# A change to a kernel

A Trainium2 kernel in raw Bass. Each change is traced through the code before it is run; then its result is given, and at the end why.

## The inputs

From the reference program:

~~~python
kernel_name = 'mk_seq_preln_d1_jaxref_r4_292138'
_drawn_inputs = setup_inputs
def setup_inputs(seed: int=0):
    np.random.seed(seed)
    _w = jnp.asarray
    def _L0_attn_setup():
        import jax, jax.numpy as jnp
        import numpy as np
        DIM = 256
        N_HEADS = 16
        HEAD_DIM = DIM // N_HEADS
        D_LATENT = 64
        B, T = (1, 1024)
        key = jax.random.key(seed)
        ks = jax.random.split(key, 6)
        s = 0.02
        return {'x': jax.random.normal(ks[0], (B, T, DIM), dtype=jnp.float32), 'W_DKV': jax.random.normal(ks[1], (DIM, D_LATENT), dtype=jnp.float32) * s, 'W_UK': jax.random.normal(ks[2], (D_LATENT, DIM), dtype=jnp.float32) * s, 'W_UV': jax.random.normal(ks[3], (D_LATENT, DIM), dtype=jnp.float32) * s, 'W_UQ': jax.random.normal(ks[4], (DIM, DIM), dtype=jnp.float32) * s, 'W_O': jax.random.normal(ks[5], (DIM, DIM), dtype=jnp.float32) * s}
    _L0_attn_in = _L0_attn_setup()
    def _L0_ffn_setup():
        import jax, jax.numpy as jnp
        import numpy as np
        D_MODEL = 256
        D_FF = 512
        NUM_EXPERTS = 8
        TOP_K = 2
        BATCH, SEQ = (2, 512)
        key = jax.random.key(seed)
        ks = jax.random.split(key, 5)
        s = 0.02
        x = jax.random.normal(ks[0], (BATCH, SEQ, D_MODEL), jnp.float32)
        Wr = jax.random.normal(ks[1], (D_MODEL, NUM_EXPERTS), jnp.float32) * s
        temp = jnp.ones((1,), jnp.float32)
        W1 = jax.random.normal(ks[2], (NUM_EXPERTS, D_MODEL, 2 * D_FF), jnp.float32) * s
        b1 = jnp.zeros((NUM_EXPERTS, 2 * D_FF), jnp.float32)
        W2 = jax.random.normal(ks[3], (NUM_EXPERTS, D_FF, D_MODEL), jnp.float32) * s
        b2 = jnp.zeros((NUM_EXPERTS, D_MODEL), jnp.float32)
        return {'x': x, 'Wr': Wr, 'temp': temp, 'W1': W1, 'b1': b1, 'W2': W2, 'b2': b2}
    _L0_ffn_in = _L0_ffn_setup()
    _d = {'L0_attn_x': _L0_attn_in['x'], 'L0_attn_W_DKV': _L0_attn_in['W_DKV'], 'L0_attn_W_UK': _L0_attn_in['W_UK'], 'L0_attn_W_UV': _L0_attn_in['W_UV'], 'L0_attn_W_UQ': _L0_attn_in['W_UQ'], 'L0_attn_W_O': _L0_attn_in['W_O'], 'L0_ffn_Wr': _L0_ffn_in['Wr'], 'L0_ffn_temp': _L0_ffn_in['temp'], 'L0_ffn_W1': _L0_ffn_in['W1'], 'L0_ffn_b1': _L0_ffn_in['b1'], 'L0_ffn_W2': _L0_ffn_in['W2'], 'L0_ffn_b2': _L0_ffn_in['b2']}
    _x0 = _d['L0_attn_x']
    _d['L0_attn_x'] = jax.random.normal(jax.random.fold_in(jax.random.key(seed), 1), (4, 1024, 256), dtype=_x0.dtype)
    del _x0
    return _d
def setup_inputs(seed=0):
    import zlib
    import numpy as np
    out = dict(_drawn_inputs(seed))
    spreads = {'L0_ffn_b1': (0.0, 0.8), 'L0_ffn_b2': (0.0, 0.8)}
    factors = {'L0_attn_W_DKV': 8.0,
     'L0_attn_W_UK': 8.0,
     'L0_attn_W_UV': 8.0,
     'L0_attn_W_UQ': 8.0,
     'L0_attn_W_O': 8.0,
     'L0_ffn_W1': 3.029,
     'L0_ffn_W2': 3.007}
    for name, (base, spread) in spreads.items():
        noise = np.random.default_rng([zlib.crc32(name.encode()), seed]).standard_normal(out[name].shape)
        drawn = base * np.exp(spread * noise) if base else spread * noise
        out[name] = jnp.asarray(drawn.astype(out[name].dtype))
    for name, factor in factors.items():
        out[name] = (out[name] * factor).astype(out[name].dtype)
    return out
~~~

## The kernel

This version passes the check below. Parts that the changes do not touch are left out, as marked.

~~~python
from contextlib import ExitStack
# ... lines 2 to 7 stand in the diff
ACT = mybir.ActivationFunctionType
AX = mybir.AxisListType
P = 128
BATCH, SEQ, D = 4, 1024, 256
NTOK = BATCH * SEQ
DC = D // P
LAT = 64
HEADS, HD = 16, 16
QUAD = 4
NQUAD = BATCH * HEADS // QUAD
CHUNK = 512
NCHUNK = NTOK // CHUNK
TPC = CHUNK // P
QT = SEQ // P
EPS = 1e-5
# ... lines 23 to 29 stand in the diff
MAXROWS = STACK + PARTS
MASKED = -3.0e38
def project_phase(nc, dram, x, w_dkv, w_uk, w_uv, w_uq):
    with ExitStack() as ctx:
        def sb(name, shape, dt=F32):
            return ctx.enter_context(nc.sbuf_tensor(name, shape, dt))
        def ps(name, shape, dt=F32):
            return ctx.enter_context(nc.psum_tensor(name, shape, dt))
        def sem(name):
            return ctx.enter_context(nc.semaphore(name))
        def pair(make, name, *rest):
            return [make(f"{name}{p}", *rest) for p in range(2)]
        ident = sb("a_ident", [P, P])
# ... lines 43 to 48 left out
        x_in = pair(sb, "a_x", [P, TPC, D])
# ... lines 50 to 59 left out
        part = [pair(sb, f"a_part_{qk}", [P, DC, PARTS, CHUNK], BF16) for qk in "qk"]
# ... lines 61 to 65 left out
        w_in = sem("a_w_in")
# ... lines 67 to 90 left out
        def steps(eng, step):
            with eng.Fori(0, NCHUNK // 2 - 1) as it:
                for c in range(2):
                    step(it * 2 + c, c, NCHUNK)
            for c in range(2):
                step(NCHUNK - 2 + c, c, 1 - c)
# ... lines 97 to 100 left out
            def load(n, c):
                sp.dma_start(x_in[c][:], x[bass.ds(n * CHUNK, CHUNK), :].rearrange(
                    "(t p) d -> p t d", p=P)).then_inc(x_ok[c], 16)
# ... lines 104 to 236 left out
        def _(pe):
# ... lines 238 to 246 left out
            def step(n, c, left):
# ... lines 248 to 251 left out
                last.then_inc(ckv_ps_ok, 1)
# ... lines 253 to 257 left out
                last.then_inc(qk_ps_ok[0], 1)
# ... lines 259 to 262 left out
                for m in range(DC):
                    last = nc.tensor.matmul(qk_ps[1][:, m, :], wuk_rh[:, m * P:(m + 1) * P], ckvT[:],
                                            start=True, stop=True)
                last.then_inc(qk_ps_ok[1], 1)
                if left >= 1:
                    pe.wait_ge(xnT_ok, n + 2)
                for t in range(TPC):
                    last = nc.tensor.matmul(tv_ps[:, t * D:(t + 1) * D], ckvT[:, t * P:(t + 1) * P], wuv[:],
                                            start=True, stop=True)
                last.then_inc(v_ps_ok, 1)
            pe.wait_ge(ident_ok, 1)
            turn(0, 0)
            pe.wait_ge(w_in, 64)
            pe.wait_ge(w_order_ok, DC * DC + DC)
            steps(pe, step)
HALF = 512
PER_HALF = HALF // P
UNITS = QT + PER_HALF
# ... lines 281 to 283 left out
def prob_unit(u):
    j, half = PROB_BLOCKS[u]
    first = max(0, j * P - half * HALF)
    return j, half, first, HALF - first, j >= half * PER_HALF
def max_unit(u):
    i, half = MAX_BLOCKS[u]
    width = min(HALF, (i + 1) * P - half * HALF)
    return i, half, width, i < (half + 1) * PER_HALF
def block_at(k):
# ... lines 293 to 299 stand in the diff
    LEAD = UNITS + 4
    COMBINE_STEPS = 5
    TURN = 2
    TOTAL = NQUAD * UNITS
    LAG = 2
# ... lines 305 to 310 stand in the diff
    max_items = []
    for unit in range(TOTAL + TURN + 1):
        if turned_at(unit) is not None:
            max_items.append(("turn", turned_at(unit)))
        if unit < TOTAL:
            max_items += [("score", unit * QUAD + h) for h in range(QUAD)]
    place = {item: k for k, item in enumerate(max_items)}
    with ExitStack() as ctx:
        def sb(name, shape, dt=F32):
            return ctx.enter_context(nc.sbuf_tensor(name, shape, dt))
        def ps(name, shape, dt=F32):
            return ctx.enter_context(nc.psum_tensor(name, shape, dt))
        def sem(name):
            return ctx.enter_context(nc.semaphore(name))
        def several(make, n, name, *rest):
            return [make(f"{name}{p}", *rest) for p in range(n)]
        ident = sb("b_ident", [P, P], BF16)
# ... lines 328 to 333 left out
        neg_max = several(sb, 2, "b_neg_max", [P, 2, QUAD, QT])
        max_part = sb("b_max_part", [P, PARTS, HT], BF16)
# ... lines 336 to 341 stand in the diff
        const0 = sem("b_const0")
        const_ok = sem("b_const_ok")
# ... lines 344 to 352 left out
        rows_ok = sem("b_rows_ok")
        rows_in = several(sem, RING, "b_rows_in")
        prob_sc_ok = sem("b_prob_sc_ok")
        prob_ok = sem("b_prob_ok")
        causal_ok = sem("b_causal_ok")
# ... lines 358 to 363 stand in the diff
            return max_ps[place["turn", g] % NM][0:PARTS * HT, 0:P // 2].bitcast(BF16)
        @block.sync
        def _(sp):
            def load(g):
                b, w = divmod(g, RING)
                if g >= RING:
                    sp.wait_ge(prob_sc_ok, PER_QUAD * (g - RING + 1))
                c, first = divmod(w * QUAD, P // HD)
                for stack, parts, reverse in ((q_st[w], dram["q_parts"], False), (k_st[w], dram["k_parts"], True)):
                    rows = parts[c].rearrange("g (r h) n -> (g r) h n", r=HD)
                    for to, part, n in RUNS:
                        start = (PARTS - n if reverse else part) * HD
                        sp.dma_start(stack[to:to + n * HD, :, :],
                                     rows[start:start + n * HD, first:first + QUAD, b * SEQ:(b + 1) * SEQ]).then_inc(
                            stack_ok[w], 16)
                if g >= 2:
                    sp.wait_ge(v_aug_ok, g - 1)
                sp.dma_start(v_in[g % 2][:], dram["v"].rearrange("(b t p) d -> b p t d", b=BATCH, p=P)[
                    b, :, :, w * QUAD * HD:(w + 1) * QUAD * HD]).then_inc(v_in_ok[g % 2], 16)
            def store(g):
                sp.wait_ge(acc_out[1], g + 1)
# ... lines 385 to 399 stand in the diff
                    for n in range(PARTS):
                        sp.dma_start(q_st[w][STACK + n:STACK + n + 1, :, :].rearrange("o h (t n) -> o (h t) n", n=P),
                                     max_rows[(g - 1) % 2][n * HT:(n + 1) * HT, :]).then_inc(rows_in[w], 16)
                if g >= 2:
# ... lines 404 to 409 stand in the diff
                nc.gpsimd.memset(tile[:], 0.0).then_inc(const0, 1)
            pool.wait_ge(const0, 2)
            nc.gpsimd.affine_select(out=ident[:], in_=ident[:], compare_op=ALU.not_equal, fill=1.0, base=0,
# ... lines 413 to 418 left out
            def v_copy(g):
                pool.wait_ge(v_in_ok[g % 2], 16 * (g // 2 + 1))
                if g >= 2:
# ... lines 422 to 427 stand in the diff
                if u == PER_HALF and g + 1 < NQUAD:
                    v_copy(g + 1)
                for n in range(unit * QUAD, (unit + 1) * QUAD):
                    if prob_unit(block_at(n)[0] % UNITS)[4]:
                        pool.wait_ge(prob_ok, n + 1)
# ... lines 433 to 438 stand in the diff
                halves = neg_max[g % 2]
                both = halves[:, 0, :, PER_HALF:QT]
                whole = halves[:, 0, :, :].rearrange("p h t -> p (h t)")
                if step == 0:
# ... lines 443 to 449 left out
                elif step == 2:
                    dve.wait_ge(chain, 4 * g + 2)
                    nc.vector.tensor_tensor(max_rest[:], whole, max_part[:, 0, :], ALU.subtract).then_inc(chain, 1)
# ... lines 453 to 455 left out
                elif step == 4:
                    dve.wait_ge(chain, 4 * g + 4)
                    nc.vector.tensor_tensor(max_part[:, 2, :], max_rest[:], max_part[:, 1, :],
                                            ALU.subtract).then_inc(max_part_ok, 1)
            for unit in range(TOTAL):
                g = unit // UNITS
                for n in range(unit * QUAD, (unit + 1) * QUAD):
                    block, h = block_at(n)
                    i, half, width, diagonal = max_unit(block % UNITS)
# ... lines 465 to 508 left out
        def _(pe):
# ... lines 510 to 543 left out
            def products(unit):
                g, u = divmod(unit, UNITS)
                j, half, first, width, diagonal = prob_unit(u)
# ... lines 547 to 553 left out
                else:
                    pe.wait_ge(prob_ok, index_of(unit, QUAD - 1) + 1)
# ... lines 556 to 562 left out
            def max_rows_transposed(g):
                pe.wait_ge(max_part_ok, g + 1)
                bank_free(("turn", g))
                nc.tensor.transpose(turned_ps(g), max_part[:].rearrange("p a n -> p (a n)"), ident[:]).then_inc(
                    rows_ps_ok, 1)
            pe.wait_ge(const_ok, 2)
            for unit in range(TOTAL + LEAD + LAG):
                if turned_at(unit) is not None:
                    max_rows_transposed(turned_at(unit))
                for n in range(unit * QUAD, (unit + 1) * QUAD):
                    if unit < TOTAL:
                        max_scores(n)
                    if 0 <= unit - LEAD < TOTAL:
                        prob_scores(n - LEAD * QUAD)
                if unit - LEAD - LAG >= 0:
                    products(unit - LEAD - LAG)
BT = SEQ // P
# ... lines 580 to 604 stand in the diff
    with ExitStack() as ctx:
        def sb(name, shape, dt=F32):
            return ctx.enter_context(nc.sbuf_tensor(name, shape, dt))
        def ps(name, shape, dt=F32):
            return ctx.enter_context(nc.psum_tensor(name, shape, dt))
        def sem(name):
            return ctx.enter_context(nc.semaphore(name))
# ... lines 612 to 621 left out
        x_in = sb("c_x_in", [P, BT, D])
# ... lines 623 to 646 left out
        slot = pair(sb, "r_slot", [P, TOP, BT], I32)
# ... lines 648 to 651 left out
        before = sb("r_before", [P, P], BF16)
# ... lines 653 to 660 left out
        pad_row = sb("r_pad_row", [P, ROW])
        pad_slot_f = sb("r_pad_slot_f", [P, EXPERTS])
        pad_slot = sb("r_pad_slot", [1, EXPERTS], I32)
        filled = sb("r_filled", [P, EXPERTS])
# ... lines 665 to 674 stand in the diff
        router_ps = ps("c_router_ps", [P, 3, EXPERTS * BT])
# ... lines 676 to 690 left out
        step = sem("c_step")
# ... lines 692 to 711 left out
        def _(sp):
            def load(b):
                if b:
                    sp.wait_ge(inv_den_ok, b)
                sp.dma_start(den_in[:], dram["den"][b * HEADS:(b + 1) * HEADS, :].rearrange(
                    "h (t n) -> (h t) n", n=P)).then_inc(den_in_ok, 16)
                if b:
                    sp.wait_ge(proj_ok, b * PAIRS)
                context = dram["ctx"].rearrange("g (q s) n -> s (g q) n", s=2)[0]
                sp.dma_start(heads[:], context[b * D:(b + 1) * D, :].rearrange("(c p) n -> p c n", p=P)).then_inc(
                    ctx_in_ok, 16)
                if b:
                    sp.wait_ge(x2_ok, b * PAIRS)
                if b == 0:
                    sp.dma_start(wo[:], w_o.rearrange("(c p) n -> p c n", p=P)).then_inc(small_in, 16)
                    sp.dma_start(wr[:], w_r.rearrange("(c p) n -> p c n", p=P)).then_inc(small_in, 16)
                    sp.dma_start(temp_in[:], temp.rearrange("(o n) -> o n", o=1).to_broadcast([P, 1])).then_inc(
                        small_in, 16)
                sp.dma_start(x_in[:], x[b * SEQ:(b + 1) * SEQ, :].rearrange("(t p) d -> p t d", p=P)).then_inc(
                    x_in_ok, 16)
            load(0)
# ... lines 733 to 740 stand in the diff
                            [P, b_dram[n].shape[1]])).then_inc(loaded, 16)
# ... lines 742 to 745 left out
            sp.dma_start(out[NTOK:OUT_ROWS, :], pad_row[:, 0:D]).then_inc(spare_st, 16)
            for n in range(SPARE):
                first = EXPERTS * REGION + n * P
                sp.dma_start(dram["rows"][first:first + P, :], pad_row[:]).then_inc(spare_st, 16)
            sp.wait_ge(pad_slot_ok, 1)
            for e in range(EXPERTS):
                first = sp.value_load(pad_slot[0:1, e:e + 1], min_val=0, max_val=EXPERTS * REGION - P)
                sp.dma_start(dram["rows"][bass.ds(first, P), :], pad_row[:]).then_inc(spare_st, 16)
            sp.wait_ge(spare_st, 16 * (1 + SPARE + EXPERTS))
            sp.wait_ge(x2_st, 16 * BATCH)
        @block.gpsimd
        def _(pool):
# ... lines 758 to 765 left out
            nc.gpsimd.memset(ident[:], 0.0).then_inc(zeroed, 1)
# ... lines 767 to 769 left out
            nc.gpsimd.affine_select(out=ident[:], in_=ident[:], compare_op=ALU.not_equal, fill=1.0, base=0,
                                    pattern=[[-1, P]], channel_multiplier=1).then_inc(const_ok, 1)
            nc.gpsimd.affine_select(out=before[:], in_=before[:], compare_op=ALU.is_gt, fill=0.0, base=0,
# ... lines 773 to 779 stand in the diff
            nc.gpsimd.iota(pad_row[:, ROW_ID:ROW].bitcast(I32), [[0, 1]], base=NTOK,
                           channel_multiplier=1).then_inc(pad_row_ok, 1)
            def scatter(b, k, row, done):
                pool.wait_ge(slot_ok, TOP * b + k + 1)
                for t in range(BT):
                    to = bass.IndirectOffsetOnAxis(ap=slot[b % 2][:, k, t:t + 1], axis=0)
                    nc.gpsimd.indirect_dma_start(out=dram["rows"], out_offset=to, in_=row[:, t, :],
                                                 in_offset=None).then_inc(done, 16)
            for b in range(BATCH):
# ... lines 789 to 791 left out
                nc.gpsimd.tensor_copy(second_row[:, :, ROW_W], second_weight[b % 2][:]).then_inc(second_ok, 1)
                nc.gpsimd.tensor_copy(second_row[:, :, ROW_ID].bitcast(I32), token_id[b % 2][:]).then_inc(second_ok, 1)
# ... lines 794 to 800 left out
        def _(dve):
            done = [0]
            def then(ins):
                done[0] += 1
                ins.then_inc(step, 1)
                dve.wait_ge(step, done[0])
            def wide(ap, n=EXPERTS):
                return ap.unsqueeze(2).to_broadcast([P, ap.shape[1], n])
# ... lines 809 to 813 left out
            def normalise(b):
                dve.wait_ge(ctx_in_ok, 16 * (b + 1))
                for k in range(SPREADS):
# ... lines 817 to 819 left out
                    nc.vector.tensor_tensor(half, half, spread_ps[n % 2][:], ALU.mult).then_inc(heads_ok, 1)
# ... lines 821 to 841 left out
            def layer_norm(b):
# ... lines 843 to 849 left out
                for t in range(BT):
                    last = nc.vector.tensor_scalar(first_row[b % 2][:, t, 0:D], x2[:, t, :], mean_var[:, t, 0:1],
                                                   rstd[:, t:t + 1], ALU.subtract, ALU.mult)
                    if t % 2:
                        last.then_inc(xn_ok, 1)
            def route(b):
# ... lines 856 to 871 left out
                nc.vector.tensor_tensor(gap[:], top[1][:], top[0][:], ALU.subtract).then_inc(gap_ok, 1)
# ... lines 873 to 890 left out
                for k in range(TOP):
                    then(nc.vector.tensor_tensor(picked[:], one_hot[k][:], place[:].rearrange("p e t -> p t e"),
                                                 ALU.mult))
                    then(nc.vector.tensor_reduce(slot_f[:], picked[:], AX.X, ALU.add))
                    nc.vector.tensor_copy(slot[b % 2][:, k, :], slot_f[:]).then_inc(slot_ok, 1)
            def tables():
                then(nc.vector.tensor_tensor(pad_slot_f[:], region[:], start[:], ALU.add))
# ... lines 898 to 915 stand in the diff
                                                    in1=tile_f[0:1, :], op0=ALU.mult, op1=ALU.add))
# ... lines 917 to 939 left out
        def _(act):
# ... lines 941 to 944 left out
            for b in range(BATCH):
                for t in range(PAIRS):
                    act.wait_ge(xnT_ps_ok, b * PAIRS + t + 1)
                    nc.scalar.activation(xnT[t % 2][:].rearrange("p t c n -> p (t c n)"), xnT_ps[:],
                                         ACT.Copy).then_inc(xnT_ok, 1)
# ... lines 950 to 955 left out
                nc.scalar.activation(second_row[:, :, 0:D], first_row[b % 2][:, :, 0:D],
                                     ACT.Copy).then_inc(copy_ok, 1)
        @block.tensor
        def _(pe):
# ... lines 960 to 969 left out
            def project(b, t):
# ... lines 971 to 978 left out
                last.then_inc(proj_ok, 1)
            def normal_turned(b, t):
# ... lines 981 to 984 left out
                for i in range(2):
                    for c in range(DC):
                        last = nc.tensor.transpose(xnT_ps[:, (i * DC + c) * P:(i * DC + c + 1) * P],
                                                   first_row[b % 2][:, 2 * t + i, c * P:(c + 1) * P], ident[:])
                last.then_inc(xnT_ps_ok, 1)
            def router(b, t):
                pe.wait_ge(xnT_ok, b * PAIRS + t + 1)
                if t == 0 and b:
                    pe.wait_ge(slot_ok, TOP * b)
                for i in range(2):
                    for c in range(DC):
                        last = nc.tensor.matmul(logit_ps[:, 2 * t + i, :], xnT[t % 2][:, i, c, :], wr[:, c, :],
                                                start=(c == 0), stop=(c == DC - 1))
                if t == PAIRS - 1:
                    last.then_inc(logit_ps_ok, 1)
# ... lines 1000 to 1012 left out
            for b in range(BATCH):
# ... lines 1014 to 1018 left out
                for t in range(PAIRS + 1):
                    if t < PAIRS:
                        normal_turned(b, t)
# ... lines 1022 to 1028 stand in the diff
        def ps(name, shape, dt=F32):
            return ctx.enter_context(nc.psum_tensor(name, shape, dt))
        def sem(name):
# ... lines 1032 to 1044 stand in the diff
        a_ps = [ps(f"e_a_ps{n}", [P, FF]) for n in range(2)]
        g_ps = [ps(f"e_g_ps{n}", [P, FF]) for n in range(2)]
        hiddenT_ps = ps("e_hiddenT_ps", [P, FF])
# ... lines 1048 to 1053 stand in the diff
        g_sum_ok = sem("e_g_sum_ok")
        a_sum_ok = sem("e_a_sum_ok")
        y_sum_ok = sem("e_y_sum_ok")
# ... lines 1057 to 1062 stand in the diff
        y_ok = sem("e_y_ok")
# ... lines 1064 to 1077 stand in the diff
                return (n - back) // B
# ... lines 1079 to 1101 stand in the diff
                    in_offset=None, compute_op=ALU.add).then_inc(added, 16)
                pool.wait_ge(added, (n + 1) * 16)
                pool.sem_inc(landed, 1)
            for n in range(SLOT_LEAD):
                add(n, n)
            with pool.Fori(0, LOOPS) as it:
                for c in range(SLOT_LEAD, SLOT_LEAD + U):
                    add(it * U + c, c)
# ... lines 1110 to 1119 stand in the diff
            def bias_of(expert, layer, first, width):
                return bias[layer][:, bass.ds(expert, 1), first:first + width].rearrange("p e n -> p (e n)")
            def gated(n, c):
                expert = expert_of(n)
# ... lines 1124 to 1126 left out
                dve.wait_ge(a_ok, n + 1)
                nc.vector.tensor_tensor(hidden[c % 2][:], a_ps[c % 2][:], bias_of(expert, 0, 0, FF),
                                        ALU.add).then_inc(a_sum_ok, 1)
                dve.wait_ge(a_sum_ok, n + 1)
# ... lines 1131 to 1169 stand in the diff
                pe.wait_ge(rows_ok[c % B], (cycle(n, c) + 1) * 16)
                if not isinstance(n, int) or n >= 1:
                    pe.wait_ge(rowsT_ok, n)
                for d in range(DC):
                    last = nc.tensor.transpose(rowsT_ps[:, d * P:(d + 1) * P], rows[c % B][:, d * P:(d + 1) * P],
                                               ident[:])
                last.then_inc(rowsT_ps_ok, 1)
# ... lines 1177 to 1189 stand in the diff
                for f in range(FC):
                    last = nc.tensor.transpose(hiddenT_ps[:, f * P:(f + 1) * P], hidden[c % 2][:, f * P:(f + 1) * P],
# ... lines 1192 to 1203 stand in the diff
                    rows_turned(n + 1, c + 1)
                if value is None or n < SLOT_TILES:
                    up(n, c, expert_of(n))
                if value is None or n >= 2:
                    down(n - 2, c - 2, expert_of(n - 2))
# ... lines 1209 to 1216 stand in the diff
        "k_parts": nc.dram_tensor("k_parts", [DC, PARTS, P, NTOK], BF16).ap(),
# ... lines 1218 to 1233 stand in the diff
    import numpy as _np
    import concourse.bacc as _bacc
# ... lines 1236 to 1246 left out
~~~

## The check

Each version is built for the chip and then run in the instruction-level simulator with its race detector on. The run must end, and the outputs must be finite and agree with the reference within bounds. A version can fail by a data race, a semaphore race, a deadlock, NaN or inf, wrong values, a read of memory that it has not written, or a refusal by the build. The simulator fills memory that was never written with NaN and refuses most reads of bytes that still belong to an earlier tile.

## Change 1, to the kernel above

~~~diff
--- before.py
+++ after.py
@@ -2,6 +2,7 @@
 import concourse.bass as bass
 from concourse import mybir
 F32 = mybir.dt.float32
+F32R = mybir.dt.float32r
 BF16 = mybir.dt.bfloat16
 I32 = mybir.dt.int32
 ALU = mybir.AluOpType
@@ -23,7 +24,11 @@
 SCALE = HD ** -0.5
 EXPERTS, TOP, FF = 8, 2, 512
 FC = FF // P
-FC_EARLY = 3
+W1_COLS = DC * 2 * FF
+W_COLS = W1_COLS + FC * D
+W_RING = 4
+PIECE = 256
+PIECES = W_COLS // PIECE
 PARTS = 3
 RUNS = [(0, 0, 3), (3 * HD, 0, 2), (5 * HD, 0, 1)]
 STACK = 6 * HD
@@ -293,7 +298,7 @@
     return k // (2 * QUAD) * 2 + k % 2, k % (2 * QUAD) // 2
 def index_of(unit, h):
     return unit // 2 * 2 * QUAD + 2 * h + unit % 2
-def attention_phase(nc, dram, w1, w1_sb, w2, w2_early, loaded):
+def attention_phase(nc, dram, w1, w2):
     RING = 4
     NM, NS = 3, 3
     NP = 16
@@ -305,6 +310,8 @@
     PER_QUAD = UNITS * QUAD
     HT = QUAD * QT
     DIAGONALS = QUAD * QT
+    SPLIT_UNITS = TOTAL // EXPERTS
+    SPLIT_FIRST = 8
     def turned_at(unit):
         g, u = divmod(unit - TURN, UNITS)
         return g - 1 if u == 0 and 1 <= g <= NQUAD else None
@@ -336,6 +343,9 @@
         max_rest = sb("b_max_rest", [P, HT])
         max_rows = several(sb, 2, "b_max_rows", [PARTS * HT, P], BF16)
         ctx_out = several(sb, 2, "b_ctx_out", [P, SEQ])
+        w_raw = sb("b_w_raw", [P, W_COLS])
+        w_hi = sb("b_w_hi", [P, W_COLS], F32R)
+        w_lo = sb("b_w_lo", [P, W_COLS], F32R)
         max_ps = several(ps, NM, "b_max_ps", [P, HALF])
         prob_ps = several(ps, NS, "b_prob_ps", [P, HALF])
         acc_ps = several(ps, 2, "b_acc_ps", [P, HALF])
@@ -358,6 +368,10 @@
         pv_ok = sem("b_pv_ok")
         acc_out = several(sem, 2, "b_acc_out")
         ctx_st = several(sem, 2, "b_ctx_st")
+        raw_ok = sem("b_raw_ok")
+        hi_ok = sem("b_hi_ok")
+        lo_ok = sem("b_lo_ok")
+        split_st = sem("b_split_st")
         block = ctx.enter_context(nc.Block())
         LOADS = 2 * len(RUNS)
         def turned_ps(g):
@@ -385,15 +399,26 @@
                 sp.dma_start(dram["ctx"][g], ctx_out[g % 2][:]).then_inc(ctx_st[g % 2], 16)
                 sp.dma_start(dram["den"][g * QUAD:(g + 1) * QUAD, :],
                              ctx_out[g % 2][1:P:2 * HD, :]).then_inc(ctx_st[g % 2], 16)
+            def load_raw(e):
+                sp.dma_start(w_raw[:, 0:W1_COLS].rearrange("p (c n) -> p c n", c=DC),
+                             w1[e].rearrange("(c p) n -> p c n", p=P)).then_inc(raw_ok, 16)
+                sp.dma_start(w_raw[:, W1_COLS:W_COLS].rearrange("p (f n) -> p f n", f=FC),
+                             w2[e].rearrange("(f p) n -> p f n", p=P)).then_inc(raw_ok, 16)
+            def store_split(e):
+                sp.dma_start(dram["w_hi"][e], w_hi[:].bitcast(F32)).then_inc(split_st, 16)
+                sp.dma_start(dram["w_lo"][e], w_lo[:].bitcast(F32)).then_inc(split_st, 16)
             load(0)
             for g in range(NQUAD + 2):
                 if g + 1 < NQUAD:
                     load(g + 1)
-                if g < EXPERTS:
-                    sp.dma_start(w1_sb[:, g, :, :], w1[g].rearrange("(c p) n -> p c n", p=P)).then_inc(loaded, 16)
-                elif g < EXPERTS + FC_EARLY:
-                    f = g - EXPERTS
-                    sp.dma_start(w2_early[f][:], w2.rearrange("e (f p) n -> f p e n", p=P)[f]).then_inc(loaded, 16)
+                if g == 0:
+                    load_raw(0)
+                if g >= 3 and g % 2 == 1:
+                    e = (g - 3) // 2
+                    sp.wait_ge(lo_ok, PIECES * (e + 1))
+                    store_split(e)
+                    if e + 1 < EXPERTS:
+                        load_raw(e + 1)
                 if 0 <= g - 1 < NQUAD:
                     w = (g - 1) % RING
                     sp.wait_ge(rows_ok, g)
@@ -404,6 +429,7 @@
                     store(g - 2)
             for p in range(2):
                 sp.wait_ge(ctx_st[p], 32 * (NQUAD // 2))
+            sp.wait_ge(split_st, 32 * EXPERTS)
         @block.gpsimd
         def _(pool):
             for n, tile in enumerate((ident, mask_max)):
@@ -422,6 +448,16 @@
                     pool.wait_ge(pv_ok, UNITS * (g - 1))
                 nc.gpsimd.tensor_copy(v_aug[g % 2][:, :, :, :, 0], v_in[g % 2][:].rearrange(
                     "p t (h r) -> p t h r", h=QUAD)).then_inc(v_aug_ok, 1)
+            def split(e, k):
+                cols = slice(k * PIECE, (k + 1) * PIECE)
+                if k == 0:
+                    pool.wait_ge(raw_ok, 32 * (e + 1))
+                    if e:
+                        pool.wait_ge(split_st, 32 * e)
+                nc.gpsimd.tensor_copy(w_hi[:, cols], w_raw[:, cols]).then_inc(hi_ok, 1)
+                pool.wait_ge(hi_ok, e * PIECES + k + 1)
+                nc.gpsimd.tensor_tensor(w_lo[:, cols], w_raw[:, cols], w_hi[:, cols].bitcast(F32),
+                                        ALU.subtract).then_inc(lo_ok, 1)
             v_copy(0)
             for unit in range(TOTAL):
                 g, u = divmod(unit, UNITS)
@@ -433,6 +469,9 @@
                         nc.gpsimd.affine_select(out=prob[n % NP][:, 0:P], in_=prob[n % NP][:, 0:P],
                                                 compare_op=ALU.is_ge, fill=0.0, base=0, pattern=[[1, P]],
                                                 channel_multiplier=-1).then_inc(causal_ok, 1)
+                e, k = divmod(unit, SPLIT_UNITS)
+                if SPLIT_FIRST <= k < SPLIT_FIRST + PIECES:
+                    split(e, k - SPLIT_FIRST)
         @block.vector
         def _(dve):
             def combine(g, step):
@@ -580,25 +619,30 @@
 REGION = NTOK + P
 ROW_W, ROW_ID, ROW = D, D + 1, D + 2
 SLOT_TILES = (TOP * NTOK + EXPERTS * (P - 1)) // P
-ROW_BUFS = 5
-SLOT_UNROLL = 2 * ROW_BUFS
-SLOT_LEAD = 2 + (SLOT_TILES - 2) % SLOT_UNROLL
-SPARE = SLOT_TILES + 1 - TOP * NTOK // P
+ROW_BUFS = 6
+SLOT_UNROLL = ROW_BUFS
+SLOT_LEAD = 3 + (SLOT_TILES - 3) % SLOT_UNROLL
+AHEAD = 2
+TABLE = SLOT_TILES + AHEAD
+SPARE = TABLE - TOP * NTOK // P
 OUT_ROWS = NTOK + P
-def mixed_phase(nc, dram, x, w_o, w_r, temp, b_dram, w2, w1_sb, w2_early, loaded, out):
+def mixed_phase(nc, dram, x, w_o, w_r, temp, b_dram, out):
     with ExitStack() as ctx:
         def sb(name, shape, dt=F32):
             return ctx.enter_context(nc.sbuf_tensor(name, shape, dt))
-        tile_expert = sb("m_tile_expert", [1, SLOT_TILES + 1], I32)
-        tile_row = sb("m_tile_row", [1, SLOT_TILES + 1], I32)
+        tile_expert = sb("m_tile_expert", [1, TABLE], I32)
+        tile_row = sb("m_tile_row", [1, TABLE], I32)
+        tiles_done = sb("m_tiles_done", [1, EXPERTS], I32)
+        loaded = ctx.enter_context(nc.semaphore("m_loaded"))
+        w_in = ctx.enter_context(nc.semaphore("m_w_in"))
         ident = sb("m_ident", [P, P])
+        w_ring = [sb(f"m_w_{part}", [P, W_RING, W_COLS], F32R) for part in ("hi", "lo")]
         bias = [sb("m_b1", [P, EXPERTS, 2 * FF]), sb("m_b2", [P, EXPERTS, D])]
-        w2_sb = w2_early + [sb(f"m_w2_{f}", [P, EXPERTS, D]) for f in range(FC_EARLY, FC)]
-        weights = (w1_sb, w2_sb, bias, loaded)
-        route_phase(nc, dram, x, w_o, w_r, temp, b_dram, w2, weights, ident, tile_expert, tile_row, out)
-        expert_phase(nc, dram, weights, ident, tile_expert, tile_row, out)
-def route_phase(nc, dram, x, w_o, w_r, temp, b_dram, w2, weights, ident, tile_expert, tile_row, out):
-    _, w2_sb, bias, loaded = weights
+        weights = (w_ring, bias, loaded, w_in)
+        route_phase(nc, dram, x, w_o, w_r, temp, b_dram, weights, ident, tile_expert, tile_row, tiles_done, out)
+        expert_phase(nc, dram, weights, ident, tile_expert, tile_row, tiles_done, out)
+def route_phase(nc, dram, x, w_o, w_r, temp, b_dram, weights, ident, tile_expert, tile_row, tiles_done, out):
+    w_ring, bias, loaded, w_in = weights
     BIG = 3.0e38
     PAIRS = BT // 2
     SPREADS = DC * SEQ // CHUNK
@@ -665,10 +709,10 @@
         tiles = sb("r_tiles", [P, EXPERTS])
         tiles_end = sb("r_tiles_end", [P, EXPERTS])
         jump = sb("r_jump", [P, EXPERTS])
-        tile_index = sb("r_tile_index", [P, SLOT_TILES + 1])
-        passed = x_in[:].rearrange("p t d -> p (t d)")[:, 0:(SLOT_TILES + 1) * EXPERTS].rearrange(
+        tile_index = sb("r_tile_index", [P, TABLE])
+        passed = x_in[:].rearrange("p t d -> p (t d)")[:, 0:TABLE * EXPERTS].rearrange(
             "p (n e) -> p n e", e=EXPERTS)
-        tile_f = sb("r_tile_f", [P, SLOT_TILES + 1])
+        tile_f = sb("r_tile_f", [P, TABLE])
         spread_ps = pair(ps, "c_spread_ps", [P, CHUNK])
         proj_ps = [ps(f"c_proj_ps{n}", [P, 2, D]) for n in range(PAIRS)]
         xnT_ps = ps("c_xnT_ps", [P, 2 * D])
@@ -733,8 +777,8 @@
             for b in range(BATCH):
                 if b + 1 < BATCH:
                     load(b + 1)
-                for f in range(FC_EARLY, FC) if b == 0 else ():
-                    sp.dma_start(w2_sb[f][:], w2.rearrange("e (f p) n -> f p e n", p=P)[f]).then_inc(loaded, 16)
+                for part, of in zip(w_ring, (dram["w_hi"], dram["w_lo"])):
+                    sp.dma_start(part[:, b, :].bitcast(F32), of[b]).then_inc(w_in, 16)
                 for e in range(b * EXPERTS // BATCH, (b + 1) * EXPERTS // BATCH):
                     for n in range(2):
                         sp.dma_start(bias[n][:, e, :], b_dram[n][e:e + 1, :].to_broadcast(
@@ -773,7 +817,7 @@
                                     pattern=[[1, P]], channel_multiplier=-1).then_inc(const_ok, 1)
             for tile, pattern, base0, by in ((order, [[0, BT], [-1, EXPERTS]], EXPERTS, 0),
                                              (token_f, [[P, BT]], 0, 1),
-                                             (tile_index, [[1, SLOT_TILES + 1]], 0, 0),
+                                             (tile_index, [[1, TABLE]], 0, 0),
                                              (region, [[REGION, EXPERTS]], 0, 0)):
                 nc.gpsimd.iota(tile[:], pattern, base=base0, channel_multiplier=by,
                                allow_small_or_imprecise_dtypes=True).then_inc(const_ok, 1)
@@ -898,18 +942,19 @@
                 nc.vector.tensor_copy(pad_slot[:], pad_slot_f[0:1, :]).then_inc(pad_slot_ok, 1)
                 then(nc.vector.tensor_scalar(filled[:], start[:], 1.0 / P, None, ALU.mult))
                 then(nc.vector.tensor_tensor(passed, filled[:].unsqueeze(1).to_broadcast(
-                    [P, SLOT_TILES + 1, EXPERTS]), wide(tile_index[:]), ALU.is_gt))
+                    [P, TABLE, EXPERTS]), wide(tile_index[:]), ALU.is_gt))
                 then(nc.vector.tensor_reduce(tiles[:], passed.rearrange("p n e -> p e n"), AX.X, ALU.add))
                 then(nc.vector.tensor_tensor_scan(tiles_end[:], ones_row[:, 0:EXPERTS], tiles[:], 0.0, ALU.mult,
                                                   ALU.add))
+                nc.vector.tensor_copy(tiles_done[:], tiles_end[0:1, :])
                 then(nc.vector.tensor_scalar(jump[:], tiles[:], -float(P), float(REGION), ALU.mult, ALU.add))
                 then(nc.vector.tensor_tensor(passed, wide(tile_index[:]),
-                                             tiles_end[:].unsqueeze(1).to_broadcast([P, SLOT_TILES + 1, EXPERTS]),
+                                             tiles_end[:].unsqueeze(1).to_broadcast([P, TABLE, EXPERTS]),
                                              ALU.is_ge))
                 then(nc.vector.tensor_reduce(tile_f[:], passed, AX.X, ALU.add))
                 then(nc.vector.tensor_scalar(tile_expert[:], tile_f[0:1, :], float(EXPERTS - 1), None, ALU.min))
                 then(nc.vector.tensor_tensor(passed, passed,
-                                             jump[:].unsqueeze(1).to_broadcast([P, SLOT_TILES + 1, EXPERTS]),
+                                             jump[:].unsqueeze(1).to_broadcast([P, TABLE, EXPERTS]),
                                              ALU.mult))
                 then(nc.vector.tensor_reduce(tile_f[:], passed, AX.X, ALU.add))
                 then(nc.vector.scalar_tensor_tensor(out=tile_row[:], in0=tile_index[0:1, :], scalar=float(P),
@@ -1022,7 +1067,7 @@
                     if t:
                         router(b, t - 1)
                 counts(b)
-def expert_phase(nc, dram, weights, ident, tile_expert, tile_row, out):
+def expert_phase(nc, dram, weights, ident, tile_expert, tile_row, tiles_done, out):
     with ExitStack() as ctx:
         def sb(name, shape, dt=F32):
             return ctx.enter_context(nc.sbuf_tensor(name, shape, dt))
@@ -1032,13 +1077,13 @@
             return ctx.enter_context(nc.semaphore(name))
         U, B = SLOT_UNROLL, ROW_BUFS
         LOOPS = (SLOT_TILES - SLOT_LEAD) // U
-        w1_sb, w2_sb, bias, loaded = weights
+        (w_hi, w_lo), bias, loaded, w_in = weights
         rows = [sb(f"e_rows{n}", [P, ROW]) for n in range(B)]
-        rowsT = [sb(f"e_rowsT{n}", [P, D]) for n in range(2)]
+        rowsT = [[sb(f"e_rowsT_{part}{n}", [P, D], F32R) for n in range(2)] for part in ("hi", "lo")]
         g_sum = [sb(f"e_g_sum{n}", [P, FF]) for n in range(2)]
         gate = [sb(f"e_gate{n}", [P, FF]) for n in range(2)]
         hidden = [sb(f"e_hidden{n}", [P, FF]) for n in range(2)]
-        hiddenT = [sb(f"e_hiddenT{n}", [P, FF]) for n in range(2)]
+        hiddenT = [[sb(f"e_hiddenT_{part}{n}", [P, FF], F32R) for n in range(2)] for part in ("hi", "lo")]
         token = [sb(f"e_token{n}", [P, 1], I32) for n in range(B)]
         y = [sb(f"e_y{n}", [P, D]) for n in range(B)]
         rowsT_ps = ps("e_rowsT_ps", [P, D])
@@ -1048,6 +1093,7 @@
         y_ps = [ps(f"e_y_ps{n}", [P, D]) for n in range(2)]
         rows_ok = [sem(f"e_rows_ok{n}") for n in range(B)]
         rowsT_ps_ok = sem("e_rowsT_ps_ok")
+        rowsT_hi_ok = sem("e_rowsT_hi_ok")
         rowsT_ok = sem("e_rowsT_ok")
         g_ok = sem("e_g_ok")
         a_ok = sem("e_a_ok")
@@ -1057,6 +1103,7 @@
         gate_ok = sem("e_gate_ok")
         hidden_ok = sem("e_hidden_ok")
         hiddenT_ps_ok = sem("e_hiddenT_ps_ok")
+        hiddenT_hi_ok = sem("e_hiddenT_hi_ok")
         hiddenT_ok = sem("e_hiddenT_ok")
         y_ps_ok = sem("e_y_ps_ok")
         token_ok = sem("e_token_ok")
@@ -1064,14 +1111,15 @@
         turn = sem("e_turn")
         added = sem("e_added")
         landed = sem("e_landed")
+        w_ready = sem("e_w_ready")
         block = ctx.enter_context(nc.Block())
-        def steps(eng, step):
+        def steps(eng, step, tail):
             for n in range(SLOT_LEAD):
                 step(n, n, n)
             with eng.Fori(0, LOOPS) as it:
                 for t in range(SLOT_LEAD, SLOT_LEAD + U):
                     step(it * U + t, t, None)
-            for n in range(SLOT_TILES, SLOT_TILES + 2):
+            for n in range(SLOT_TILES, SLOT_TILES + tail):
                 step(n, n, n)
         def cycle(n, c, back=0):
             if isinstance(n, int):
@@ -1079,23 +1127,23 @@
             return (n - c) // B + (c - back) // B
         @block.sync
         def _(sp):
-            def load(n, c):
-                row = sp.value_load(tile_row[0:1, n:n + 1] if isinstance(n, int) else tile_row[0:1, bass.ds(n, 1)],
-                                    min_val=0, max_val=EXPERTS * REGION + (SPARE - 1) * P)
-                sp.dma_start(rows[c % B][:], dram["rows"][bass.ds(row, P), :]).then_inc(rows_ok[c % B], 16)
-            for n in range(SLOT_LEAD + 1):
-                if n >= B:
-                    sp.wait_ge(y_ok, n + 1)
-                load(n, n)
-            with sp.Fori(0, LOOPS) as it:
-                for c in range(SLOT_LEAD, SLOT_LEAD + U):
-                    sp.wait_ge(y_ok, it * U + c + 2)
-                    load(it * U + c + 1, c + 1)
+            sp.wait_ge(w_in, 32 * W_RING)
+            sp.sem_inc(w_ready, W_RING)
+            for e in range(W_RING, EXPERTS):
+                done = sp.value_load(tiles_done[0:1, e - W_RING:e - W_RING + 1], min_val=0, max_val=SLOT_TILES)
+                sp.wait_ge(y_ok, done + B)
+                for part, of in ((w_hi, dram["w_hi"]), (w_lo, dram["w_lo"])):
+                    sp.dma_start(part[:, e % W_RING, :].bitcast(F32), of[e]).then_inc(w_in, 16)
+                sp.wait_ge(w_in, 32 * (e + 1))
+                sp.sem_inc(w_ready, 1)
         @block.gpsimd
         def _(pool):
             pool.sem_inc(landed, B)
             def add(n, c):
                 pool.wait_ge(y_ok, n + 1 + B)
+                pool.sem_inc(turn, 1)
+                nc.gpsimd.tensor_copy(token[c % B][:], rows[c % B][:, ROW_ID:ROW].bitcast(I32)).then_inc(token_ok, 1)
+                pool.wait_ge(token_ok, n + 1 + B)
                 pool.sem_inc(turn, 1)
                 nc.gpsimd.indirect_dma_start(
                     out=out, out_offset=bass.IndirectOffsetOnAxis(ap=token[c % B][:], axis=0), in_=y[c % B][:],
@@ -1110,10 +1158,12 @@
         @block.vector
         def _(dve):
             dve.sem_inc(y_ok, B)
-            dve.wait_ge(loaded, 16 * (3 * EXPERTS + FC))
-            def rows_turned(n, c):
-                dve.wait_ge(rowsT_ps_ok, n + 1)
-                nc.vector.tensor_copy(rowsT[c % 2][:], rowsT_ps[:]).then_inc(rowsT_ok, 1)
+            dve.sem_inc(token_ok, B)
+            dve.wait_ge(loaded, 16 * 2 * EXPERTS)
+            def rows_rest(n, c):
+                dve.wait_ge(rowsT_hi_ok, n + 1)
+                nc.vector.tensor_tensor(rowsT[1][c % 2][:], rowsT_ps[:], rowsT[0][c % 2][:].bitcast(F32),
+                                        ALU.subtract).then_inc(rowsT_ok, 1)
             def expert_of(n):
                 return dve.value_load(tile_expert[0:1, n:n + 1] if isinstance(n, int) else
                                       tile_expert[0:1, bass.ds(n, 1)], min_val=0, max_val=EXPERTS - 1)
@@ -1131,39 +1181,66 @@
                 dve.wait_ge(gate_ok, n + 1)
                 nc.vector.tensor_tensor(hidden[c % 2][:], hidden[c % 2][:], gate[c % 2][:],
                                         ALU.mult).then_inc(hidden_ok, 1)
-            def weighted(n, c):
+            def hidden_rest(n, c):
+                dve.wait_ge(hiddenT_hi_ok, n + 1)
+                nc.vector.tensor_tensor(hiddenT[1][c % 2][:], hiddenT_ps[:], hiddenT[0][c % 2][:].bitcast(F32),
+                                        ALU.subtract).then_inc(hiddenT_ok, 1)
+            def biased(n, c):
                 expert = expert_of(n)
                 dve.wait_ge(landed, n + 1)
                 dve.wait_ge(y_ps_ok, n + 1)
                 nc.vector.tensor_tensor(y[c % B][:], y_ps[c % 2][:], bias_of(expert, 1, 0, D),
                                         ALU.add).then_inc(y_sum_ok, 1)
-                nc.vector.tensor_copy(token[c % B][:], rows[c % B][:, ROW_ID:ROW].bitcast(I32)).then_inc(token_ok, 1)
-                dve.wait_ge(y_sum_ok, n + 1)
-                nc.vector.tensor_scalar(y[c % B][:], y[c % B][:], rows[c % B][:, ROW_W:ROW_W + 1], None,
-                                        ALU.mult).then_inc(y_ok, 1)
             def step(n, c, value):
+                if value is None or 3 <= n < SLOT_TILES + 3:
+                    biased(n - 3, c - 3)
+                if value is None or 2 <= n < SLOT_TILES + 2:
+                    hidden_rest(n - 2, c - 2)
                 if value is None or n + 1 < SLOT_TILES:
-                    rows_turned(n + 1, c + 1)
+                    rows_rest(n + 1, c + 1)
                 if value is None or n < SLOT_TILES:
                     gated(n, c)
-                if value is None or n >= 2:
-                    weighted(n - 2, c - 2)
-            rows_turned(0, 0)
-            steps(dve, step)
+            rows_rest(0, 0)
+            steps(dve, step, 3)
         @block.scalar
         def _(act):
+            def load(n, c):
+                act.wait_ge(token_ok, n + 1)
+                row = act.value_load(tile_row[0:1, n:n + 1] if isinstance(n, int) else tile_row[0:1, bass.ds(n, 1)],
+                                     min_val=0, max_val=EXPERTS * REGION + (SPARE - 1) * P)
+                act.dma_start(rows[c % B][:], dram["rows"][bass.ds(row, P), :]).then_inc(rows_ok[c % B], 16)
+            def rows_high(n, c):
+                act.wait_ge(rowsT_ps_ok, n + 1)
+                if not isinstance(n, int) or n >= 2:
+                    act.wait_ge(a_ok, n - 1)
+                nc.scalar.activation(rowsT[0][c % 2][:], rowsT_ps[:], ACT.Copy).then_inc(rowsT_hi_ok, 1)
             def silu(n, c):
                 act.wait_ge(g_sum_ok, n + 1)
                 nc.scalar.activation(gate[c % 2][:], g_sum[c % 2][:], ACT.Silu).then_inc(gate_ok, 1)
-            def hidden_turned(n, c):
+            def hidden_high(n, c):
                 act.wait_ge(hiddenT_ps_ok, n + 1)
-                nc.scalar.activation(hiddenT[c % 2][:], hiddenT_ps[:], ACT.Copy).then_inc(hiddenT_ok, 1)
+                if not isinstance(n, int) or n >= 2:
+                    act.wait_ge(y_ps_ok, n - 1)
+                nc.scalar.activation(hiddenT[0][c % 2][:], hiddenT_ps[:], ACT.Copy).then_inc(hiddenT_hi_ok, 1)
+            def weighted(n, c):
+                act.wait_ge(y_sum_ok, n + 1)
+                nc.scalar.activation(y[c % B][:], y[c % B][:], ACT.Copy,
+                                     scale=rows[c % B][:, ROW_W:ROW_W + 1]).then_inc(y_ok, 1)
             def step(n, c, value):
+                if value is None or 2 <= n < SLOT_TILES + 2:
+                    hidden_high(n - 2, c - 2)
+                if value is None or n + 1 < SLOT_TILES:
+                    rows_high(n + 1, c + 1)
+                if value is None or 3 <= n < SLOT_TILES + 3:
+                    weighted(n - 3, c - 3)
+                if value is None or n + AHEAD < TABLE:
+                    load(n + AHEAD, c + AHEAD)
                 if value is None or n < SLOT_TILES:
                     silu(n, c)
-                if value is None or 1 <= n <= SLOT_TILES:
-                    hidden_turned(n - 1, c - 1)
-            steps(act, step)
+            for n in range(AHEAD):
+                load(n, n)
+            rows_high(0, 0)
+            steps(act, step, 3)
         @block.tensor
         def _(pe):
             def rows_turned(n, c):
@@ -1177,13 +1254,23 @@
             def expert_of(n):
                 return pe.value_load(tile_expert[0:1, n:n + 1] if isinstance(n, int) else
                                      tile_expert[0:1, bass.ds(n, 1)], min_val=0, max_val=EXPERTS - 1)
+            def moving(part, slot, first, width):
+                return part[:, bass.ds(slot, 1), first:first + width].rearrange("p e n -> p (e n)")
             def up(n, c, expert):
+                slot = expert % W_RING
+                pe.wait_ge(w_ready, expert + 1)
                 pe.wait_ge(rowsT_ok, n + 1)
+                x_hi, x_lo = rowsT[0][c % 2], rowsT[1][c % 2]
                 for out_ps, first, done in ((g_ps[c % 2], FF, g_ok), (a_ps[c % 2], 0, a_ok)):
                     for d in range(DC):
-                        last = nc.tensor.matmul(out_ps[:], rowsT[c % 2][:, d * P:(d + 1) * P],
-                                                w1_sb[:, bass.ds(expert, 1), d, first:first + FF].rearrange(
-                                                    "p e n -> p (e n)"), start=(d == 0), stop=(d == DC - 1))
+                        at = d * 2 * FF + first
+                        chunk = slice(d * P, (d + 1) * P)
+                        nc.tensor.matmul(out_ps[:], x_hi[:, chunk], moving(w_hi, slot, at, FF),
+                                         start=(d == 0), stop=False)
+                        nc.tensor.matmul(out_ps[:], x_hi[:, chunk], moving(w_lo, slot, at, FF),
+                                         start=False, stop=False)
+                        last = nc.tensor.matmul(out_ps[:], x_lo[:, chunk], moving(w_hi, slot, at, FF),
+                                                start=False, stop=(d == DC - 1))
                     last.then_inc(done, 1)
             def hidden_turned(n, c):
                 pe.wait_ge(hidden_ok, n + 1)
@@ -1192,12 +1279,20 @@
                                                ident[:])
                 last.then_inc(hiddenT_ps_ok, 1)
             def down(n, c, expert):
-                pe.wait_ge(y_ok, n - 1 + B)
+                slot = expert % W_RING
+                if not isinstance(n, int) or n >= 2:
+                    pe.wait_ge(y_sum_ok, n - 1)
                 pe.wait_ge(hiddenT_ok, n + 1)
+                h_hi, h_lo = hiddenT[0][c % 2], hiddenT[1][c % 2]
                 for f in range(FC):
-                    last = nc.tensor.matmul(y_ps[c % 2][:], hiddenT[c % 2][:, f * P:(f + 1) * P],
-                                            w2_sb[f][:, bass.ds(expert, 1), :].rearrange("p e n -> p (e n)"),
-                                            start=(f == 0), stop=(f == FC - 1))
+                    at = W1_COLS + f * D
+                    chunk = slice(f * P, (f + 1) * P)
+                    nc.tensor.matmul(y_ps[c % 2][:], h_hi[:, chunk], moving(w_hi, slot, at, D),
+                                     start=(f == 0), stop=False)
+                    nc.tensor.matmul(y_ps[c % 2][:], h_hi[:, chunk], moving(w_lo, slot, at, D),
+                                     start=False, stop=False)
+                    last = nc.tensor.matmul(y_ps[c % 2][:], h_lo[:, chunk], moving(w_hi, slot, at, D),
+                                            start=False, stop=(f == FC - 1))
                 last.then_inc(y_ps_ok, 1)
             def step(n, c, value):
                 if value is None or n + 1 < SLOT_TILES:
@@ -1209,8 +1304,7 @@
                 if value is None or 1 <= n <= SLOT_TILES:
                     hidden_turned(n - 1, c - 1)
             rows_turned(0, 0)
-            pe.wait_ge(loaded, 16 * (3 * EXPERTS + FC))
-            steps(pe, step)
+            steps(pe, step, 2)
 def build(nc, x, w_dkv, w_uk, w_uv, w_uq, w_o, w_r, temp, w1, b1, w2, b2, out):
     dram = {
         "q_parts": nc.dram_tensor("q_parts", [DC, PARTS, P, NTOK], BF16).ap(),
@@ -1218,16 +1312,14 @@
         "v": nc.dram_tensor("v_rows", [NTOK, D], F32).ap(),
         "ctx": nc.dram_tensor("ctx_cols", [NQUAD, P, SEQ], F32).ap(),
         "den": nc.dram_tensor("ctx_dens", [BATCH * HEADS, SEQ], F32).ap(),
+        "w_hi": nc.dram_tensor("w_hi", [EXPERTS, P, W_COLS], F32).ap(),
+        "w_lo": nc.dram_tensor("w_lo", [EXPERTS, P, W_COLS], F32).ap(),
         "rows": nc.dram_tensor("slot_rows", [EXPERTS * REGION + SPARE * P, ROW], F32).ap(),
     }
     x = x.rearrange("b t d -> (b t) d")
     project_phase(nc, dram, x, w_dkv, w_uk, w_uv, w_uq)
-    with ExitStack() as ctx:
-        w1_sb = ctx.enter_context(nc.sbuf_tensor("w1_sb", [P, EXPERTS, DC, 2 * FF], F32))
-        w2_early = [ctx.enter_context(nc.sbuf_tensor(f"w2_sb{f}", [P, EXPERTS, D], F32)) for f in range(FC_EARLY)]
-        loaded = ctx.enter_context(nc.semaphore("loaded"))
-        attention_phase(nc, dram, w1, w1_sb, w2, w2_early, loaded)
-        mixed_phase(nc, dram, x, w_o, w_r, temp, (b1, b2), w2, w1_sb, w2_early, loaded, out)
+    attention_phase(nc, dram, w1, w2)
+    mixed_phase(nc, dram, x, w_o, w_r, temp, (b1, b2), out)
 _INS = ["L0_attn_x", "L0_attn_W_DKV", "L0_attn_W_UK", "L0_attn_W_UV", "L0_attn_W_UQ", "L0_attn_W_O", "L0_ffn_Wr",
         "L0_ffn_temp", "L0_ffn_W1", "L0_ffn_b1", "L0_ffn_W2", "L0_ffn_b2"]
 def kernel(**inputs):
~~~

### Trace

1. The diff, hunk by hunk.
   - Constants: `W1_COLS` = 2048, `W_COLS` = 3072, `W_RING` = 4, `PIECES` = 12.
   - Attention: w1/w2 preloads go. `w_raw`, `w_hi`, `w_lo` come, with `raw_ok`, `hi_ok`, `lo_ok`, `split_st`; Pool gains `split`, SP gains `load_raw` and `store_split`.
   - Sizes: `ROW_BUFS` = 6, `SLOT_UNROLL` = 6, `AHEAD` = 2, new `TABLE` and `SPARE`.
   - Mixed and route: `w_ring`, `tiles_done`, `w_in`; tables are `TABLE` wide.
   - Expert: hi/lo `rowsT` and `hiddenT`; row loads move to ACT, weight loads to SP, token copies to Pool, the weighting to ACT; matmuls are triple F32R; tails are 3, 3 and 2.
   - Build: DRAM `w_hi` and `w_lo`.

2. Split schedule. `NQUAD` = 16, `UNITS` = 12, `TOTAL` = 192, `SPLIT_UNITS` = 24. Expert e is split in units 24e+8 to 24e+19, and 8+12 = 20 fits in 24. Could SP's `sp.wait_ge(lo_ok, PIECES * (e + 1))` at g = 2e+3 block something Pool needs? Pool must reach quad 2e+1, u = 7. The rows of that quad go out in SP trip 2e+2, before the wait. For e = 0, g = 3 needs unit 19 (quad 1), whose rows left at g = 2. For e = 7, g = 17 is the last trip, and quad 15's rows left at g = 16. No cycle. In the other direction, Pool at quad 2e, u = 8 needs raw e, issued in SP trip 2e+1 ahead of that trip's row DMAs. That trip's `load(2e+2)` needs `v_aug_ok` 2e+1, which `v_copy(2e)` gives in quad 2e-1.

3. Split data. Can `load_raw(e+1)` overwrite `w_raw` early? It follows lo_ok = 12(e+1), and each lo piece waited on `hi_ok`, so both reads are over. Can Pool overwrite `w_hi` during a store? `pool.wait_ge(split_st, 32 * e)` demands both stores of every earlier expert. Final `sp.wait_ge(split_st, 32 * EXPERTS)` closes the DRAM side before the later phase. Each DMA wait uses a full total, as the Trainium skill requires in "DMA: Bandwidth & Descriptors".

4. Space. Attention loses 88 KiB and gains 36. Mixed had 64+32+40 = 136 KiB of weights and biases and now has 96+40 = 136. Route grows by tens of bytes only. The expert phase adds about 8 KiB: roughly 37 over 136, under the usable 208. The PSUM tensors are unchanged.

5. Tables. `SLOT_TILES` = 9208//128 = 71, `TABLE` = 73, `SPARE` = 9, `SLOT_LEAD` = 3+68%6 = 5, `LOOPS` = 66/6 = 11. `passed` needs 584 of 2048 elements. With at least 64 real tiles, tile 72 lands at most 8 spare tiles in, equal to `SPARE - 1`. `tiles_done` is written with no semaphore; is it read early? Later DVE instructions are followed by counted waits through `then`, the in-order completion the `t % 2` increments in `layer_norm` also use, and SP reads it only in the next phase's block.

6. Bias and weights. `loaded` gets 2*8 DMAs = 256 = `16 * 2 * EXPERTS`. `w_in` gets 8 DMAs = 128 = `32 * W_RING`. SP then replaces slot e%4 after `sp.wait_ge(y_ok, done + B)`. `tiles_done[e-4]` is the cumulative count through expert e-4, so all its tiles have been weighted and hence finished `down`. `w_ready` goes 4 to 8 and PE waits `expert + 1`. Deadlock at the first tile n of expert 4? `y_ok` can cover tiles through n-3 before `up(n)`. It needs only three tiles among experts 1 to 3, with about eight expected per expert.

7. Row ring. `act.wait_ge(token_ok, n + 1)` with DVE's initial 6: loads 0 to 5 go free, and load 6 needs Pool's copy for tile 0. That copy waits on `y_ok` 7, i.e. `weighted(0)` in ACT step 3; load 6 is in step 4. A middle step n = 20 loads tile 22, needing tile 16, weighted in step 19. Tile n-6's rows are read by PE, ACT and Pool, and all precede that copy. `token` is rewritten only after `pool.wait_ge(added, (n + 1) * 16)` of earlier trips.

8. Mixed increments. `y_ok` is raised by DVE (+6) and ACT; `token_ok` by DVE and Pool. Could the counts be met without DVE's part? ACT's first increment waits on `y_sum_ok`, raised by DVE after its `sem_inc`; Pool's follows `y_ok`. Both chains are ordered.

9. Step n across engines. PE does rows_turned(n+1), up(n), down(n-2), hidden_turned(n-1). ACT does hidden_high(n-2), rows_high(n+1), weighted(n-3), load(n+2), silu(n). DVE does biased(n-3), hidden_rest(n-2), rows_rest(n+1), gated(n). biased(n-3) needs down(n-3) from PE step n-1; hidden_high(n-2) needs hidden_turned(n-2) from PE step n-1; rows_high(n+1) needs PE's first action of step n, whose row was loaded in ACT step n-1. gated(n) needs up(n), which needs only rows_rest(n). No cycle.

10. Buffer reuse. `rowsT[0]` is rewritten after `a_ok` n, past up(n-1); `hiddenT[0]` after `y_ps_ok` of the tile two back. `hiddenT_ps` is rewritten by hidden_turned(n-1), which has no hiddenT wait itself; down(n-2) just before waits on `hiddenT_ok` n-1, covering ACT's and DVE's reads. `g_ps` and `a_ps`: up(n) needs rows_rest(n), behind gated(n-2) on DVE. `hidden[n%2]`: rows_rest(n+1) sits behind PE's hidden_turned(n-2); at n = 71 nothing is gated. `y_ps` reuse closes by `pe.wait_ge(y_sum_ok, n - 1)`. `y` closes by `landed`. ACT's and DVE's reads of one bank are ordered by the `_hi_ok` semaphores, so no PSUM collision.

11. Ends. Loop trips reach n = 70 unconditionally: tile 71 is transposed, split on ACT and DVE alike, and tile 72 is loaded. Tails cover biased and weighted through 70, hidden through 70, down through 70. Load 72 has no consumer wait: its DMA writes `rows[0]` after tile 66's readers, and no later instruction touches that buffer. It is an unwaited DMA at kernel end, with no data conflict; a semaphore clear at scope exit is not visible in the printed lines.

12. Operand legality. Both matmul operands are F32R with 512 or 256 columns within one bank. DVE takes one PSUM input; Pool touches SBUF only. ACT takes a [P,1] SBUF scale. The weight DMAs go through `.bitcast(F32)`, avoiding the cast that the Trainium skill restricts to GpSimd DMAs. Whether the build demands an F32R-typed producer behind those DMAs, the Trainium skill does not say. `expert % W_RING` yields 0 to 3. Numerically hi*hi + hi*lo + lo*hi drops only lo*lo, and each group starts once and stops once.

13. Weighing. No failing line is found. Remaining doubts are a build rule on F32R producers and the unwaited load 72. The riskiest access is SP's overwrite of a ring slot PE reads, closed by `sp.wait_ge(y_ok, done + B)`. The forecast is a pass.

Verdict before the run: it passes the check (chance of passing: 73 in 100).

### Result

The version failed with a semaphore race.

~~~text
SemaphoreRace: The program ends on core 0 but no engine of the core is ordered after these semaphore increments. Wait for each on core 0 before the program ends (a plain Pool drain also waits for Pool's own DMAs):
  semaphore $200 e_rows_ok0: Activation (I-13251) (incremented it to 208)
~~~

## Trying a fix

Step 11 already names it: load 72 lacks a consumer wait. 72 % 6 = 0 selects `e_rows_ok0`; loads 0, 6 to 72 are 13, hence 208, issued by Activation. Some engine must wait for 208; ACT, its issuer, can do so after its tail. Other row loads have PE's wait.

~~~diff
--- before.py
+++ after.py
@@ -1242,4 +1242,5 @@
             rows_high(0, 0)
             steps(act, step, 3)
+            act.wait_ge(rows_ok[(TABLE - 1) % B], (cycle(TABLE - 1, TABLE - 1) + 1) * 16)
         @block.tensor
         def _(pe):
~~~

The new wait is on `rows_ok[0]` for (12 + 1) * 16 = 208, the full total, so ACT is ordered after load 72 before the block ends. Load 72 is issued before the wait and depends on nothing after it, so no deadlock arises. No memory is added and nothing else moves. The remaining risk is a fault the end-of-program report hid, such as wrong values from the F32R split. Chance of passing: 88 in 100.

The patched version passed the check.

The pass confirms that the unwaited last load was the only fault this check raised; it does not show behaviour on a chip, where the patched version was not run. The patch cures the fault: Activation waits for the landed data before its part of the block ends. Only the wait after its last step is added, and no part of the change is given up. The printed lines show no other place to mend.

## Why change 1 failed

The rule comes from the message: some engine must be ordered after each DMA's semaphore increment before the program ends. Whether anything reads the loaded bytes does not enter into it.

Before the change the look-ahead was one tile. SP loaded up to tile 71, and PE's last `rows_turned` in the loop waited for that one.

On a chip. Harm is unclear: the load feeds no output, and the Trainium skill says a full count means landed data.

The trace in hindsight. Step 11 reached the place and dismissed it: "It is an unwaited DMA at kernel end, with no data conflict". It assumed that an unread buffer makes a missing completion wait harmless, and left the question to a semaphore clear that is not visible. Comparing the last increment with PE's largest wait on the same semaphore, 192 for tile 66, was enough. The printed code also treats end waits as needed: SP closes attention with `sp.wait_ge(split_st, 32 * EXPERTS)` and the route block with waits on `spare_st` and `x2_st`. Step 13 then listed load 72 as a doubt and still forecast a pass.

Step 2 has raw e issued in SP trip 2e+1 for every e, but `load_raw(0)` goes out in trip 0; the error is on the safe side. Step 6 asked for one tile too many: with `y_ok` covering tiles through n-3, the last tile of expert 0 is covered when experts 1 to 3 hold two tiles, not three; the error is on the safe side. Step 9 says that `up(n)` "needs only rows_rest(n)", but it also waits on `w_ready`, which step 6 had covered. The F32R producer doubt of step 12 is settled for this build and simulator only, since the patched version keeps those DMAs and passes.

To carry over. When a change lengthens a prefetch look-ahead, compare for each semaphore the last DMA increment with the largest wait. A surplus load nobody reads still needs some engine ordered after its completion before the program ends; for Pool's own DMAs a plain Pool drain also does.
